# A change to a kernel

A Trainium2 kernel in raw Bass. Each change is traced through the code before it is run; then its result is given, and at the end why.

## The inputs

From the reference program:

~~~python
kernel_name = 'mk_seq_postln_d1_jaxref_r4_b46bf4'
~~~

The reference program's inputs, by name, type and shape:

~~~text
L0_attn_x: float32 [2, 2048, 256]
L0_attn_w_qkv: float32 [768, 256]
L0_attn_w_o: float32 [256, 256]
L0_attn_ln1_g: float32 [256]
L0_attn_ln1_b: float32 [256]
L0_attn_ln2_g: float32 [256]
L0_attn_ln2_b: float32 [256]
L0_attn_mlp_w1: float32 [1024, 256]
L0_attn_mlp_b1: float32 [1024]
L0_attn_mlp_w2: float32 [256, 1024]
L0_attn_mlp_b2: float32 [256]
L0_ffn_wqkv: float32 [2, 256, 1536]
L0_ffn_q_scale: float32 [2, 64]
L0_ffn_k_scale: float32 [2, 64]
L0_ffn_wo: float32 [2, 512, 256]
L0_ffn_ln_g: float32 [2, 256]
L0_ffn_ln_b: float32 [2, 256]
L0_ffn_w1: float32 [2, 256, 1364]
L0_ffn_b1: float32 [2, 1364]
L0_ffn_w2: float32 [2, 682, 256]
L0_ffn_b2: float32 [2, 256]
~~~

## The kernel

This version passes the check below. Parts that the changes do not touch are left out, as marked.

~~~python
from contextlib import ExitStack
import concourse.bass as bass
import numpy as np
from concourse import mybir
F32 = mybir.dt.float32
F32R = mybir.dt.float32r
I32 = mybir.dt.int32
ALU = mybir.AluOpType
ACT = mybir.ActivationFunctionType
AX = mybir.AxisListType
P = 128
B, SEQ, D = 2, 2048, 256
TOK = B * SEQ
NCH = TOK // P
U = 4
ITERS = NCH // U
KD = D // P
GT = 4 * P
NGRP = TOK // GT
LAYERS = 2
EPS = 1e-5
RING = 4
SPLIT = 8
VRING = 4
MASKED = -1.0e30
BIG = 3.0e38
class Attention:
    def __init__(self, heads, dim, rows, row_step):
        self.NH, self.DH = heads, dim
        self.NP = heads // 2
        self.R = rows
        self.RS = row_step
        self.HPT = P // row_step
        self.NT = heads // self.HPT
        self.OC = heads * dim
        self.KO = self.OC // P
        self.QKV = 3 * self.OC
        self.WCOLS = KD * self.QKV + self.KO * D
    def head(self, p, i):
        row, tiles = p % self.HPT, 2 * (p // self.HPT)
        return (tiles + i) * self.HPT + row
ATT_A = Attention(heads=16, dim=16, rows=48, row_step=64)
ATT_B = Attention(heads=8, dim=64, rows=64, row_step=64)
class Mlp:
    def __init__(self, hidden, gated, turns, z_banks, first_z_banks, early):
        self.H, self.gated = hidden, gated
        self.TURNS, self.Y = turns, turns[2:6]
        self.Z, self.FIRST_Z = z_banks, first_z_banks
        self.EARLY = early
        self.NF = -(-hidden // P)
        self.rows = [min(P, hidden - P * f) for f in range(self.NF)]
        self.FULL = hidden // P * P
        self.REST = hidden - self.FULL
        self.LAST = 64 + self.REST
        self.IN = 2 * self.FULL + self.LAST if gated else hidden
        self.WCOLS = KD * self.IN + self.NF * D
MLP_A = Mlp(4 * D, False, (0, 4, 5, 6, 7, 3), (1, 2), (0, 1), 4)
MLP_B = Mlp(int(D * 4 * 2 / 3), True, (0, 2, 6, 7, 1, 3), (4, 5), (0, 2), 2)
WA = max(ATT_A.WCOLS, ATT_B.WCOLS)
WM = max(MLP_A.WCOLS, MLP_B.WCOLS)
A_FIRST, A_LAST = -3, NCH + 2
def a_chunk(n):
    return 0 <= n < NCH
def a_batch_first(n):
    return n % (NCH // B) == 0
def a_keys(n):
    before, now = (n - 1) % 3, n % 3
    lo, hi = min(before, now), max(before, now)
    return slice(lo, hi + 1, hi - lo), (0 if now == lo else 1)
def a_round(i):
    return i // 4, i % 4
def a_steps():
    return [(s, r, 4 * s + r) for s in range(A_FIRST, A_LAST) for r in range(4)]
B_FIRST, B_LAST = -3, NCH + 2
def b_chunk(n):
    return 0 <= n < NCH
# ... lines 77 to 83 stand in the diff
    return n % 3 == 2
def b_extras(layer, n):
    return layer * (NCH - B) + (n + 1) - (n // (NCH // B) + 1)
def b_followed(n):
    return b_chunk(n + 1) and not b_batch_first(n + 1)
def b_rolls(layer, n):
    return sum(m % 3 == n % 3 and b_followed(m) for m in [*range(NCH)] * layer + [*range(n + 1)])
def b_columns(n):
    return slice(0 if b_batch_first(n) else -1, P)
def b_projected(n, part):
    return [(1, 2, 5), (3, 4, 6)][n][part] if n < 2 else 3 * n + (2, 1, 3)[part]
def b_steps():
    return range(B_FIRST, B_LAST)
def build(nc, io):
    x_state = nc.dram_tensor("x_state", ((LAYERS + 1) * TOK, D), F32, kind="Internal").ap()
    x_state_sh = nc.dram_tensor("x_state_sh", ((LAYERS + 1) * (TOK + P), P), F32, kind="Internal").ap()
    x_extra = nc.dram_tensor("x_extra", (LAYERS * NCH, 8, P), F32, kind="Internal").ap()
    x_mid = nc.dram_tensor("x_mid", (TOK, D), F32, kind="Internal").ap()
    x_mid_sh = nc.dram_tensor("x_mid_sh", (TOK + P, P), F32, kind="Internal").ap()
    ctx = ExitStack()
    with ctx:
        def sbuf(name, shape, dt=F32, at=ctx):
            return at.enter_context(nc.sbuf_tensor(name, shape, dt))
        def sem(name):
            return ctx.enter_context(nc.semaphore(name))
        psum = ctx.enter_context(nc.psum_tensor("psum", [P, 8, 512], F32))
        bank = [psum[:, i, :] for i in range(8)]
        work = bank[0:3]
        scores = bank[3:5]
        probs_t = bank[5:7]
        heads_out = bank[7]
        w_raw = sbuf("w_raw", [P, max(WA, WM)])
        wa_hi, wa_lo = sbuf("wa_hi", [P, WA], F32R), sbuf("wa_lo", [P, WA], F32R)
        wm_hi, wm_lo = sbuf("wm_hi", [P, WM], F32R), sbuf("wm_lo", [P, WM], F32R)
        ident = sbuf("ident", [P, P])
        zero_row = sbuf("zero_row", [P, 2, P])
        minus_half = sbuf("minus_half", [P, 16])
        vec_a = sbuf("vec_a", [P, 16])
        vec_b = sbuf("vec_b", [P, 16])
        row_b2 = sbuf("row_b2", [P, D])
        g_in = [sbuf(f"g_in{i}", [P, 4, 3, P]) for i in range(2)]
        g_z = sbuf("g_z", [P, 4, D])
        warm = sbuf("warm", [P, 1])
        f_stats = sbuf("f_stats", [P, 4, 6])
        f_mv = sbuf("f_mv", [P, 4, 2])
        f_ve = sbuf("f_ve", [P, 4])
        f_rstd = sbuf("f_rstd", [P, 4])
        g_stats = sbuf("g_stats", [P, 4, 6])
        g_mv = sbuf("g_mv", [P, 4, 2])
        g_ve = sbuf("g_ve", [P, 4])
        g_rstd = sbuf("g_rstd", [P, 4])
        g_h32 = sbuf("g_h32", [P, KD, GT])
        g_h_hi, g_h_lo = sbuf("g_h_hi", [P, KD, GT], F32R), sbuf("g_h_lo", [P, KD, GT], F32R)
        y_out = sbuf("y_out", [P, 2, D])
        x_in = sbuf("x_in", [P, U, 2, P])
        x_res = sbuf("x_res", [P, 2, D])
        b_h_hi, b_h_lo = sbuf("b_h_hi", [P, 2, D], F32R), sbuf("b_h_lo", [P, 2, D], F32R)
        h_hi, h_lo = b_h_hi[:, 0, :], b_h_lo[:, 0, :]
        a_o_hi, a_o_lo = b_h_hi[:, 1, :], b_h_lo[:, 1, :]
        mask = sbuf("mask", [P, 2 * P])
# ... lines 144 to 153 left out
        b_probs = sbuf("b_probs", [P, 2, 4, 1 + P], at=b_ctx)
        bp_now, bp_before = [sbuf(n, [P, 2, 4, P], at=b_ctx) for n in ("bp_now", "bp_before")]
        extra_t = sbuf("extra_t", [8, P], at=b_ctx)
# ... lines 157 to 215 left out
        SA = sems("a", """load0 load1 load2 load3 res0 res1 store0 store1 params phase_set
            ln_step ln_rstd z_ready xt_ready h32_ready h_hi h_lo
            projected v_copied qk_hi qk_lo stack_t kt_copied qt_copied
            scores_ready max_ready exp_ready pt_ready pt_copied select_ready pv_done head_copied
            out_steps o_ready o_hi o_lo y_ready""")
        SB = sems("b", """load0 load1 load2 load3 res0 res1 store0 store1 params
            xt_ready h_hi h_lo projected v_copied q_squared k_squared norm2_part norm2_ready rnorm_ready
            rope_ready q_parts k_parts q_rot k_rot qk_t kt_hi qt_hi kt_copied qt_copied
            scores_ready max_ready exp_ready pt_ready pt_copied select_ready extra_ready extra_copied extra_saved extra before_ready roll0 roll1 roll2 kt_twice pv_done
# ... lines 225 to 242 left out
        def sp_attention_a(sp):
# ... lines 244 to 253 left out
            sp.dma_start(ident[:], io["ident"]).then_inc(consts_loaded, 16)
# ... lines 255 to 280 left out
        def sp_attention(sp, layer, opening=False):
# ... lines 282 to 302 left out
            def save_extra(n):
                sp.wait_ge(S["extra_copied"], b_extras(layer, n))
                sp.dma_start(x_extra[g0 + n], extra_t[:]).then_inc(S["extra_saved"], 16)
# ... lines 306 to 350 left out
        def sp_mlp(sp, c, S, layer, opening=False):
# ... lines 352 to 451 left out
        def pe_attention_a(pe):
            c, S = ATT_A, SA
            W0, W1, W2, O = bank[0], bank[1], bank[2], bank[3]
# ... lines 455 to 458 left out
            def transpose_z(m):
# ... lines 460 to 464 left out
                for k in range(KD):
                    mm = nc.tensor.transpose(W2[:, k * P:k * P + P], z[:, k * P:k * P + P], ident[:])
# ... lines 467 to 486 left out
            def transpose_tiles(out, stack, half):
                src = stack[:].rearrange("p h s d -> p (h s d)").bitcast(F32)
                for i in range(4):
                    t = 4 * half + i
                    mm = nc.tensor.transpose(out[:, i * P:i * P + P], src[:, t * P:t * P + P], ident[:])
# ... lines 492 to 504 left out
            def scores(n, r):
# ... lines 506 to 509 left out
                if i >= 2:
                    pe.wait_ge(S["exp_ready"], i - 1)
                pair, now = a_keys(n)
                for j in range(2):
                    for b in range(2):
                        t, rows = 2 * r + j, slice(64 * b, 64 * b + 48)
                        out = bank[4 + 2 * (i % 2) + b][:, j * 256:j * 256 + 256].rearrange("p (a k) -> p a k", a=2)
# ... lines 517 to 522 left out
            def transpose_probs(i):
                n, r = a_round(i)
                pe.wait_ge(S["exp_ready"], i + 1)
# ... lines 526 to 533 left out
                for k in range(4):
                    mm = nc.tensor.transpose(W2[:, k * P:k * P + P], a_probs[:, i % 2, k, :], ident[:])
# ... lines 536 to 550 left out
            def transpose_heads(n):
# ... lines 552 to 555 left out
                for r in range(4):
                    mm = nc.tensor.transpose(W2[:, r * P:r * P + P], head_t[:, r * P:r * P + P], ident[:])
                mm.then_inc(S["out_steps"], 1)
            def transpose_o(n):
# ... lines 560 to 563 left out
                for k in range(KD):
                    mm = nc.tensor.transpose(W1[:, k * P:k * P + P], a_o[:, k * P:k * P + P], ident[:])
# ... lines 566 to 608 left out
            pe.wait_ge(S["exp_ready"], 4 * NCH)
# ... lines 610 to 616 left out
        def pe_attention(pe, layer, opening=False):
            c, S, g0 = ATT_B, SB, layer * NCH
            W0, W1, W2, O = bank[0], bank[2], bank[1], bank[3]
            mlp, behind = mlp_behind(layer)
            early = [bank[i] for i in mlp.Z]
# ... lines 622 to 625 left out
            def transpose_x(n):
                pe.wait_ge(S[f"load{n % U}"], b_load_count(layer, n))
                if n == 2:
                    pe.wait_ge(S["v_copied"], g0 + 1)
                    if layer > 0:
                        pe.wait_ge(behind["y_added"], 4 * NGRP * layer - 1)
                if n == 3:
                    pe.wait_ge(S["h_lo"], g0 + 3)
                if n > 3:
                    pe.wait_ge(S["v_copied"], g0 + n - 1)
                    pe.wait_ge(S["r_copied"], g0 + n - 3)
                src = x_in[:, n % U, :, :].rearrange("p a d -> p (a d)")
                out = early[0][:, n * D:n * D + D] if n < 2 else W2
                for k in range(KD):
                    mm = nc.tensor.transpose(out[:, k * P:k * P + P], src[:, k * P:k * P + P], ident[:])
                mm.then_inc(S["xt_ready"], 1)
            def project(n, part, out):
                for k in range(KD):
                    mm = product3(out[:], b_h_hi[:, n % 2, k * P:k * P + P], b_h_lo[:, n % 2, k * P:k * P + P],
                                  wqkv_hi[:, k, part * 512:part * 512 + 512], wqkv_lo[:, k, part * 512:part * 512 + 512],
                                  k == 0, k == KD - 1)
                mm.then_inc(S["projected"], 1)
            def project_q(n):
                if n == 0:
                    pe.wait_ge(wa_split, (layer + 2) * SPLIT)
                if n < 2:
                    pe.wait_ge(S["h_hi"], g0 + n + 1)
                    pe.wait_ge(S["h_lo"], g0 + n + 1)
                if n >= 2:
                    pe.wait_ge(S["qt_copied"], g0 + n - 1)
                project(n, 0, W0 if n else early[0])
            def project_k(n):
                if n >= 2:
                    pe.wait_ge(S["h_hi"], g0 + n + 1)
                    pe.wait_ge(S["h_lo"], g0 + n + 1)
                    pe.wait_ge(S["kt_copied"], g0 + n - 1)
                elif n == 1:
                    pe.wait_ge(S["k_squared"], g0 + 1)
                project(n, 1, W1 if n else early[1])
            def project_v(n):
                if n == 0:
                    pe.wait_ge(S["q_squared"], g0 + 1)
                elif n == 1:
                    pe.wait_ge(behind["y_added"], 4 * NGRP * max(layer, 1))
                else:
                    pe.wait_ge(S["h_lo"], g0 + min(n + 2, NCH))
                if n >= 3:
                    pe.wait_ge(S["r_copied"], g0 + n - 2)
                project(n, 2, (early[0], O, W2)[min(n, 2)])
            def transpose_rotated(n, i):
                pe.wait_ge(S[["q_rot", "k_rot"][i]], g0 + n + 1)
                pe.wait_ge(S[["q_squared", "k_squared"][i]], g0 + min(n + 2, NCH))
                out = (W0, W1)[i]
                for t in range(4):
                    mm = nc.tensor.transpose(out[:, t * P:t * P + P], rot[i][:, t * P:t * P + P], ident[:])
                mm.then_inc(S["qk_t"], 1)
            def scores(n, r):
                i = 2 * (g0 + n) + r
                if r == 0:
                    pe.wait_ge(S["kt_copied"], g0 + n + 1)
                    pe.wait_ge(S["qt_copied"], g0 + n + 1)
                    if n > 0 and b_twice(n - 1):
# ... lines 688 to 694 stand in the diff
                    t = 2 * r + j
                    outs = []
                    for b in range(2):
                        out = bank[4 + 2 * r + b][:, j * 256:j * 256 + 256].rearrange("p (a k) -> p a k", a=2)
                        outs.append(out[:, 1, :] if b_batch_first(n) else out)
                    for q, k, first, last in ((q_t_hi, k_t_hi, True, False), (q_t_hi, k_t_lo, False, False),
                                              (q_t_lo, k_t_hi, False, True)):
                        for b in range(2):
                            rows = slice(64 * b, 64 * b + 64)
                            mm = nc.tensor.matmul(outs[b], q[rows, t, :], k[rows, t, at, :], start=first, stop=last)
                mm.then_inc(S["scores_ready"], 1)
            def transpose_probs(n, r):
                i = 2 * (g0 + n) + r
                pe.wait_ge(S["exp_ready"], i + 1)
                for k in range(4):
                    mm = nc.tensor.transpose(bank[4 + 2 * r][:, k * P:k * P + P], b_probs[:, r, k, 1:1 + P], ident[:])
# ... lines 711 to 717 stand in the diff
                pe.wait_ge(S["select_ready"], i + 1)
                if r == 0:
                    pe.wait_ge(S["v_copied"], g0 + max(n + 1, 2))
                    if n > 0:
                        pe.wait_ge(S["o_scaled"], g0 + n)
                blocks = [(v_tok[n % 3], bp_now)]
                if not b_batch_first(n):
                    blocks.insert(0, (v_roll[(n - 1) % 2], bp_before))
                    pe.wait_ge(S["extra"], 16 * b_extras(layer, n))
                    pe.wait_ge(S[f"roll{(n - 1) % 3}"], 32 * b_rolls(layer, n - 1))
                for j in range(2):
                    t = 2 * r + j
                    for of, probs_of in blocks:
                        for b in range(2):
                            rows, h = slice(64 * b, 64 * b + 64), 2 * t + b
                            mm = nc.tensor.matmul(O[rows, t * P:t * P + P], of[:, h * 64:h * 64 + 64],
                                                  probs_of[:, r, 2 * b + j, :], start=(of is blocks[0][0]), stop=(of is blocks[-1][0]),
                                                  tile_position=(0, 64 * b))
                mm.then_inc(S["pv_done"], 1)
            def spread_inverse(n):
                pe.wait_ge(S["inv_wide"], g0 + n + 1)
                pe.wait_ge(S["v_copied"], g0 + min(n + 3, NCH))
                if n == NCH - 2:
                    pe.wait_ge(S["y_ready"], g0 + NCH - 3)
                if n == NCH - 1:
                    pe.wait_ge(S["r_copied"], g0 + n)
                for t in range(4):
                    mm = nc.tensor.transpose(W2[:, t * P:t * P + P], b_inv_wide[:, t * P:t * P + P], ident[:])
                mm.then_inc(S["inv_spread"], 1)
            def out_project(n):
                if n == NCH - 4:
                    pe.wait_ge(S["r_copied"], g0 + NCH - 2)
                elif n == NCH - 3:
                    pe.wait_ge(S["kt_copied"], g0 + NCH)
# ... lines 752 to 758 stand in the diff
                    mm = product3(bank[b_out(n)][:, 0:D], b_o_hi[:, k * P:k * P + P], b_o_lo[:, k * P:k * P + P],
                                  wo_hi[:, k, :], wo_lo[:, k, :], k == 0, k == c.KO - 1)
                mm.then_inc(S["wo_ready"], 1)
            if opening == 1:
                transpose_x(0)
                transpose_x(1)
                return
            if opening == 2:
                project_q(0)
                project_k(0)
                return
            if opening == 3:
                project_q(1)
                project_k(1)
                return
            for s in b_steps():
                if b_chunk(s):
                    scores(s, 0)
                    scores(s, 1)
                if b_chunk(s - 1):
                    values(s - 1, 0)
                    values(s - 1, 1)
                    spread_inverse(s - 1)
                if s == NCH + 1:
                    pe.wait_ge(S["pt_copied"], 2 * (g0 + NCH))
                    pe_mlp(pe, MLP_B, MB, layer, opening=1)
                if s == NCH - 1:
                    out_project(s - 2)
                if b_chunk(s + 2) and s + 2 > 1:
                    project_k(s + 2)
                if b_chunk(s) and s > 0:
                    transpose_probs(s, 0)
                if b_chunk(s + 2) and s + 2 > 1:
                    project_q(s + 2)
                if b_chunk(s + 3) and s + 3 > 2:
                    transpose_x(s + 3)
                if s == 0:
                    transpose_probs(s, 0)
                if s == NCH - 2:
                    out_project(s - 2)
                if b_chunk(s) and not b_batch_first(s):
                    transpose_extra(s)
                if b_chunk(s):
                    transpose_probs(s, 1)
                if s == NCH - 1:
                    pe.wait_ge(S["kt_copied"], g0 + NCH)
                    pe.wait_ge(S["qt_copied"], g0 + NCH)
                    pe.wait_ge(S["y_ready"], g0 + NCH - 2)
                    pe_mlp(pe, MLP_B, MB, layer, opening="z")
                if b_chunk(s + 1):
                    transpose_rotated(s + 1, 1)
                    transpose_rotated(s + 1, 0)
                if s == -1:
                    transpose_x(2)
                if b_chunk(s - 2) and s not in (NCH - 2, NCH - 1):
                    out_project(s - 2)
                if s == NCH:
                    pe_mlp(pe, MLP_B, MB, layer, opening=0)
                if b_chunk(s + 2):
                    project_v(s + 2)
# ... lines 819 to 821 left out
        def hidden_bank(c, f, part=0):
            return bank[c.TURNS[(2 * f + part if c.gated else f) % 6]]
        def z_bank(c, t, k):
            return bank[(c.FIRST_Z if t % NGRP == 0 else c.Z)[k]]
        B_LOWS = [("u_lo_dve", 1), ("u_lo_pool", 1), ("u_lo_dve", 2), ("u_lo_pool", 2), ("u_lo_pool", 3), ("u_lo_dve", 3)]
        def pe_mlp(pe, c, S, layer, opening=None):
# ... lines 828 to 831 left out
            y_banks = [[bank[i] for i in c.Y[0:2]], [bank[i] for i in c.Y[2:4]]]
            def transpose_z(t, banks):
                pe.wait_ge(S["z_ready"], t + 1)
                for k in range(KD):
                    for i in range(4):
                        mm = nc.tensor.transpose(bank[banks[k]][:, i * P:i * P + P], g_z[:, i, k * P:k * P + P], ident[:])
# ... lines 838 to 931 left out
        def dve_attention_a(v):
            c, S = ATT_A, SA
            W0, W1, W2 = bank[0], bank[1], bank[2]
# ... lines 935 to 1036 left out
        def dve_attention(v, layer, opening=False):
            c, S, g0 = ATT_B, SB, layer * NCH
            W0, W1, W2, O = bank[0], bank[2], bank[1], bank[3]
# ... lines 1040 to 1088 left out
                    nc.vector.copy_predicated(at[:, :, P:2 * P], not_yet[:].bitcast(I32).unsqueeze(1).to_broadcast([P, 4, P]),
                                              low[:].unsqueeze(2).to_broadcast([P, 4, P])).then_inc(S["max_ready"], 1)
                else:
                    nc.vector.copy_predicated(at[:, :, P + 1:2 * P],
                                              not_yet[:, 1:P].bitcast(I32).unsqueeze(1).to_broadcast([P, 4, P - 1]),
                                              at[:, :, 0:P - 1]).then_inc(S["max_ready"], 1)
                v.wait_ge(S["max_ready"], 3 * i + 1)
                nc.vector.tensor_reduce(top[:, r, :], at[:, :, P + b_columns(n).start:2 * P], AX.X, ALU.max).then_inc(
                    S["max_ready"], 1)
                v.wait_ge(S["max_ready"], 3 * i + 2)
                if r == 0:
                    v.wait_ge(S["rnorm_ready"], g0 + n + 1)
                nc.vector.scalar_tensor_tensor(neg_max[:, r, :].rearrange("p (b j) -> p b j", b=2),
                                               top[:, r, :].rearrange("p (b j) -> p b j", b=2), -1.0,
                                               rnorm[:, n % 3, 4 * r:4 * r + 4].rearrange("p (j b) -> p b j", b=2),
                                               ALU.mult, ALU.mult).then_inc(S["max_ready"], 1)
            def invert_sums(n):
                v.wait_ge(S["exp_ready"], 2 * (g0 + n) + 2)
                if g0 + n > 0:
                    v.wait_ge(S["inv_wide"], g0 + n)
                nc.vector.reciprocal(b_inv[:], row_sum[:, n % 2, :]).then_inc(S["inv_ready"], 1)
            def scale_o(n):
                v.wait_ge(S["r_copied"], g0 + n + 1)
                v.wait_ge(S["pv_done"], 2 * (g0 + n) + 2)
                if g0 + n > 0:
                    v.wait_ge(S["o_lo"], g0 + n)
                nc.vector.tensor_tensor(b_o[:], O[:], b_inv_t[:], ALU.mult).then_inc(S["o_scaled"], 1)
            def o_low(n):
                v.wait_ge(S["o_hi"], g0 + n + 1)
                if n > 0:
                    v.wait_ge(S["wo_ready"], g0 + n)
                nc.vector.tensor_tensor(b_o_lo[:], b_o[:], b_o_hi[:].bitcast(F32), ALU.subtract).then_inc(S["o_lo"], 1)
            def add_residual(n):
                v.wait_ge(S["wo_ready"], g0 + n + 1)
                v.wait_ge(S[f"res{n % 2}"], 16 * ((g0 + n) // 2 + 1))
                v.wait_ge(S[f"store{n % 2}"], 32 + 32 * ((g0 + n) // 2))
                nc.vector.tensor_tensor(y_out[:, n % 2, :], bank[b_out(n)][:, 0:D], x_res[:, n % 2, :], ALU.add).then_inc(S["y_ready"], 1)
            if opening == 1:
                v.wait_ge(S["h_hi"], g0 + 2)
                nc.vector.tensor_tensor(b_h_lo[:].rearrange("p n d -> p (n d)"), bank[mlp_behind(layer)[0].Z[0]][:],
                                        b_h_hi[:].rearrange("p n d -> p (n d)").bitcast(F32), ALU.subtract).then_inc(S["h_lo"], 2)
                return
            if opening == 2:
                norms(0, 1)
                norms(0, 0)
                rotate_q(0)
                rotate_first_k()
                return
            if opening == 3:
                norms(1, 1)
                scale_k(0)
                norms(1, 0)
                return
            if opening == 4:
                if layer == 0:
                    v.wait_ge(MA["f_sum"], NGRP)
                else:
                    v.wait_ge(MB["f_sum"], layer * NGRP)
                return
            for s in b_steps():
# ... lines 1149 to 1154 stand in the diff
                if b_chunk(s + 1) and s + 1 > 0:
                    rotate_q(s + 1)
                if s == 0:
                    scale_k(s + 1)
                    h_low(s + 3)
                    dve_mlp(v, *mlp_behind(layer), None if layer == 0 else layer - 1, opening="finish")
                if b_chunk(s + 1) and s + 1 > 1:
                    scale_k(s + 1)
                if b_chunk(s - 1):
                    scale_o(s - 1)
                if s == NCH - 1:
                    dve_mlp(v, MLP_B, MB, layer, opening=1)
                    invert_sums(s)
                if s == NCH - 2:
# ... lines 1169 to 1176 stand in the diff
                    norms(s + 2, 0)
                if b_chunk(s) and s != NCH - 1:
                    invert_sums(s)
                if s == NCH - 1:
                    dve_mlp(v, MLP_B, MB, layer, opening=2)
                    dve_mlp(v, MLP_B, MB, layer, opening=3)
                if b_chunk(s + 1):
                    k_t_low(s + 1)
                    q_t_low(s + 1)
                if s == -1:
                    h_low(2)
                    dve_mlp(v, *mlp_behind(layer), None if layer == 0 else layer - 1, opening="finish_stats")
                if b_chunk(s - 2) and s not in (NCH - 2, NCH - 1):
                    add_residual(s - 2)
        def rotate(engine, i, n, done):
            x = qk[i][:, n % 2, :].rearrange("p (h d) -> p h d", d=64)
            half = 32
            def table(a, lo, hi):
                return rope[:, a, lo:hi].unsqueeze(1).to_broadcast([P, 8, hi - lo])
            engine.tensor_tensor(cos_part[i][:].rearrange("p (h d) -> p h d", d=64), x, table(2 * i, 0, 64),
                                 ALU.mult).then_inc(done, 1)
            s = squares[i][:, n % 2, :].rearrange("p (h d) -> p h d", d=64)
            engine.tensor_tensor(s[:, :, 0:half], x[:, :, half:64], table(2 * i + 1, 0, half), ALU.mult).then_inc(done, 1)
            engine.tensor_tensor(s[:, :, half:64], x[:, :, 0:half], table(2 * i + 1, half, 64), ALU.mult).then_inc(done, 1)
        def m_load_count(c, t, slot):
            per = 16 if c is MLP_A else 48
            return (t - slot) * (per // 2) + per
        def dve_mlp(v, c, S, layer, opening=None):
            vec = vec_a if c is MLP_A else vec_b
            g0c = 4 if c is MLP_A else 0
            def ln_in(slot, i):
                return g_in[slot][:, i, 0:2, :].rearrange("p a d -> p (a d)")
            def norm_stats(t, slot):
                v.wait_ge(S[f"load{slot}"], m_load_count(c, t, slot))
                for i in range(4):
                    ins = nc.vector.bn_stats(g_stats[:, i, :], ln_in(slot, i))
                ins.then_inc(S["stats"], 1)
                v.wait_ge(S["stats"], 3 * t + 1)
                for i in range(4):
                    ins = nc.vector.bn_aggr(g_mv[:, i, :], g_stats[:, i, :])
                ins.then_inc(S["stats"], 1)
                v.wait_ge(S["stats"], 3 * t + 2)
                nc.vector.tensor_scalar_add(g_ve[:], g_mv[:, :, 1], EPS).then_inc(S["stats"], 1)
            def normalize(t, slot):
                v.wait_ge(S["rstd"], t + 1)
                for i in range(4):
                    ins = nc.vector.tensor_scalar(g_z[:, i, :], ln_in(slot, i), g_mv[:, i, 0:1],
                                                  g_rstd[:, i:i + 1], ALU.subtract, ALU.mult)
                ins.then_inc(S["z_ready"], 1)
            def gain_bias(t):
                v.wait_ge(S["xt_ready"], t + 1)
                for k in range(KD):
                    nc.vector.tensor_scalar(g_h32[:, k, :], z_bank(c, t, k)[:], vec[:, g0c + k:g0c + k + 1],
                                            vec[:, g0c + 2 + k:g0c + 3 + k], ALU.mult, ALU.add).then_inc(S["h32_ready"], 1)
            def h_low(t):
                v.wait_ge(S["h_hi"], t + 1)
                nc.vector.tensor_tensor(g_h_lo[:, 1, :], g_h32[:, 1, :], g_h_hi[:, 1, :].bitcast(F32),
                                        ALU.subtract).then_inc(S["h_lo"], 1)
            def value(t, f):
                r = c.rows[f]
# ... lines 1237 to 1254 left out
            def add_product(t, slot, half):
# ... lines 1256 to 1260 left out
                for i in range(2 * half, 2 * half + 2):
                    y = bank[c.Y[i]]
# ... lines 1263 to 1367 left out
        def split_high(a, raw, hi, loaded, hi_done, cols, i, before):
            a.wait_ge(loaded, before * 16 + 16)
            at = piece(cols, i)
            nc.scalar.activation(hi[:, at], raw[:, at], ACT.Copy).then_inc(hi_done, 1)
        def act_attention_a(a):
            c, S = ATT_A, SA
            W0, W1, W2, O = bank[0], bank[1], bank[2], bank[3]
            def h_high(m):
# ... lines 1376 to 1378 left out
                nc.scalar.activation(h_hi, h32[:], ACT.Copy).then_inc(S["h_hi"], 1)
            def split_qk_high(n):
# ... lines 1381 to 1385 left out
                for i, scale, out in ((0, -c.DH ** -0.5, q_stack[:, :, 0:2, :]), (1, 1.0, k_stack[:, :, 0:3:2, :])):
                    src = W0[:, i * 256:i * 256 + 256].rearrange("p (h d) -> p h d", d=c.DH)
                    nc.scalar.activation(out, src.unsqueeze(2).to_broadcast([P, c.NH, 2, c.DH]), ACT.Copy,
                                         scale=scale).then_inc(S["qk_hi"], 1)
            def copy_v(n):
# ... lines 1391 to 1393 left out
                nc.scalar.activation(v_aug[:, n % VRING, :, 0:16], W1[:, 0:256].rearrange("p (h d) -> p h d", d=16),
                                     ACT.Copy).then_inc(S["v_copied"], 1)
            def copy_k_t(n, half):
# ... lines 1397 to 1399 left out
                nc.scalar.activation(k_t[:, 4 * half:4 * half + 4, n % 3, :], W0[:].rearrange("p (t q) -> p t q", q=P),
                                     ACT.Copy).then_inc(S["kt_copied"], 1)
            def exponentials(i):
# ... lines 1403 to 1407 left out
                for k in range(4):
                    b, j = k // 2, k % 2
                    at = j * 256 + now * P
                    ins = nc.scalar.activation(a_probs[:, i % 2, k, :], bank[4 + 2 * (i % 2) + b][:, at:at + P], ACT.Exp,
                                               bias=a_neg_max[:, n % 2, r, k:k + 1], scale=-1.0)
                ins.then_inc(S["exp_ready"], 1)
            def copy_probs(i):
# ... lines 1415 to 1418 left out
                nc.scalar.activation(p_now[:, r, :, :].rearrange("p h q -> p (h q)"), W2[:], ACT.Copy).then_inc(S["pt_copied"], 1)
            def copy_heads(n):
# ... lines 1421 to 1423 left out
                nc.scalar.activation(head_t, O[:], ACT.Copy).then_inc(S["head_copied"], 1)
            def o_high(n):
                a.wait_ge(S["out_steps"], 3 * n + 2)
                if n > 0:
                    a.wait_ge(S["out_steps"], 3 * n)
                nc.scalar.activation(a_o_hi, W1[:, 0:D], ACT.Copy).then_inc(S["o_hi"], 1)
            for s, r, i in a_steps():
# ... lines 1431 to 1442 left out
                if r == 0:
                    if a_chunk(s - 2):
                        o_high(s - 2)
# ... lines 1446 to 1453 left out
                if r == 3 and a_chunk(s + 2):
                    h_high(s + 2)
                if (s, r) == (NCH - 1, 3):
                    act_mlp(a, MLP_A, MA, None, opening=True)
        def act_attention(a, layer, opening=False):
            c, S, g0 = ATT_B, SB, layer * NCH
            W0, W1, W2 = bank[0], bank[2], bank[1]
            early = [bank[i] for i in mlp_behind(layer)[0].Z]
            def h_high(n):
                a.wait_ge(S["xt_ready"], g0 + n + 1)
                a.wait_ge(S["projected"], 3 * g0 + b_projected(n - 2, 2))
                nc.scalar.activation(b_h_hi[:, n % 2, :], W2[:, 0:D], ACT.Copy).then_inc(S["h_hi"], 1)
            def copy_qk(n, i):
                rotated, squared = (("q_rot", "q_squared"), ("k_parts", "k_squared"))[i]
                a.wait_ge(S["projected"], 3 * g0 + b_projected(n, i))
                if g0 + n >= 2:
                    a.wait_ge(S[rotated], (1, 4)[i] * (g0 + n - 1))
                src = (W0, W1)[i] if n else early[i]
                nc.scalar.activation(qk[i][:, n % 2, :], src[:], ACT.Copy)
                nc.scalar.activation(squares[i][:, n % 2, :], src[:], ACT.Square).then_inc(S[squared], 1)
            def copy_v(n):
                a.wait_ge(S["projected"], 3 * g0 + b_projected(n, 2))
                if n >= 3:
                    a.wait_ge(S["pv_done"], 2 * (g0 + n - 3) + 2)
                    if b_followed(n - 3):
                        a.wait_ge(S[f"roll{n % 3}"], 32 * b_rolls(layer, n - 3))
                nc.scalar.activation(v_tok[n % 3][:], (early[0], bank[3], W2)[min(n, 2)][:], ACT.Copy).then_inc(S["v_copied"], 1)
            def k_t_high(n):
                a.wait_ge(S["qk_t"], 2 * (g0 + n) + 1)
                if n >= 3:
                    a.wait_ge(S["scores_ready"], 2 * (g0 + n - 2) + 2)
                nc.scalar.activation(k_t_hi[:, :, b_slot(n), :], W1[:].rearrange("p (t q) -> p t q", q=P), ACT.Copy).then_inc(
                    S["kt_hi"], 1)
            def q_t_high(n):
                a.wait_ge(S["qk_t"], 2 * (g0 + n) + 2)
                if n >= 1:
                    a.wait_ge(S["scores_ready"], 2 * (g0 + n - 1) + 2)
                nc.scalar.activation(q_t_hi[:], W0[:].rearrange("p (t q) -> p t q", q=P), ACT.Copy).then_inc(S["qt_hi"], 1)
            def exponentials(n, r):
                i = 2 * (g0 + n) + r
                a.wait_ge(S["max_ready"], 3 * i + 3)
                if n > 0:
                    a.wait_ge(S["pt_ready"], i - 1)
                c0 = b_columns(n).start
                for b in range(2):
                    for j in range(2):
                        src = bank[4 + 2 * r + b][:, j * 256 + P + c0:j * 256 + 2 * P]
                        h = 4 * r + 2 * j + b
                        ins = nc.scalar.activation(b_probs[:, r, 2 * b + j, 1 + c0:1 + P], src, ACT.Exp,
                                                   bias=neg_max[:, r, 2 * b + j:2 * b + j + 1], scale=rnorm[:, n % 3, h:h + 1],
                                                   accum_out=row_sum[:, n % 2, h:h + 1])
                ins.then_inc(S["exp_ready"], 1)
            def copy_probs(n, r):
                i = 2 * (g0 + n) + r
                a.wait_ge(S["pt_ready"], i + 1)
                if n > 0:
                    a.wait_ge(S["pv_done"], i - 1)
                nc.scalar.activation(bp_now[:, r, :, :].rearrange("p k q -> p (k q)"), bank[4 + 2 * r][:], ACT.Copy).then_inc(
                    S["pt_copied"], 1)
            def copy_extra(n):
# ... lines 1514 to 1520 stand in the diff
                    a.wait_ge(zero_rows_stored, layer * 32 + 16)
                if g0 + n > 0:
                    a.wait_ge(S["inv_spread"], g0 + n)
                nc.scalar.activation(b_inv_wide[:].rearrange("p (h d) -> p h d", d=64),
                                     b_inv[:].unsqueeze(2).to_broadcast([P, 8, 64]), ACT.Copy).then_inc(S["inv_wide"], 1)
            def copy_spread(n):
                a.wait_ge(S["inv_spread"], g0 + n + 1)
                if g0 + n > 0:
                    a.wait_ge(S["o_scaled"], g0 + n)
                nc.scalar.activation(b_inv_t[:], W2[:], ACT.Copy).then_inc(S["r_copied"], 1)
            def o_high(n):
                a.wait_ge(S["o_scaled"], g0 + n + 1)
                if g0 + n > 0:
                    a.wait_ge(S["wo_ready"], g0 + n)
                nc.scalar.activation(b_o_hi[:], b_o[:], ACT.Copy).then_inc(S["o_hi"], 1)
            if opening == 1:
                a.wait_ge(S["xt_ready"], g0 + 2)
                nc.scalar.activation(b_h_hi[:].rearrange("p n d -> p (n d)"), early[0][:], ACT.Copy).then_inc(S["h_hi"], 2)
                return
            if opening == 2:
                if layer == 0:
                    a.wait_ge(MA["fin_ready"], NGRP - 1)
                else:
                    a.wait_ge(MB["fin_ready"], layer * NGRP - 1)
                copy_qk(0, 0)
                copy_qk(0, 1)
                copy_qk(1, 0)
                copy_qk(1, 1)
                nc.scalar.activation(warm[:], minus_half[:, 0:1], ACT.Exp)
                return
            for s in b_steps():
                if b_chunk(s + 1):
                    copy_v(s + 1)
                if b_chunk(s):
                    exponentials(s, 0)
                    exponentials(s, 1)
                if b_chunk(s - 1):
                    copy_spread(s - 1)
                if s == 0:
                    h_high(s + 3)
                if b_chunk(s):
                    copy_probs(s, 0)
# ... lines 1563 to 1570 stand in the diff
                    copy_probs(s, 1)
                if b_chunk(s + 3) and s + 3 > 3:
                    h_high(s + 3)
                if b_chunk(s + 1):
                    k_t_high(s + 1)
                    q_t_high(s + 1)
                if s == -1:
# ... lines 1578 to 1583 stand in the diff
                    split_high(a, w_raw, wm_hi, wm_loaded, wm_hi_done, MLP_B.WCOLS, (s - 4) // 2, layer + 1)
        def wa_pieces(layer, t):
            return range(2 * t - 2, 2 * t) if next_layer(layer) < LAYERS and 1 <= t <= SPLIT // 2 else ()
        def act_mlp(a, c, S, layer, opening=False):
            vec, b0 = (vec_a, 8) if c is MLP_A else (vec_b, 10)
            def h_high(t):
                a.wait_ge(S["h32_ready"], t * KD + KD)
                nc.scalar.activation(g_h_hi[:], g_h32[:], ACT.Copy).then_inc(S["h_hi"], 1)
            def gates(t, f):
                r = c.rows[f]
                if c.gated:
                    a.wait_ge(S["in_ready"], t * (2 * c.NF - 1) + 2 * f + 1)
                    if f >= RING:
                        a.wait_ge(S["hid_ready"], t * c.NF + (f - RING + 1))
                else:
                    a.wait_ge(S["in_ready"], t * c.NF + (f + 1))
                    if f >= RING:
                        a.wait_ge(S["u_lo_dve"], t * c.NF + (f - RING + 1))
                rows = slice(0, P) if r == P else slice(64, 64 + r)
                nc.scalar.activation(gate[f % RING][0:r, :], hidden_bank(c, f)[rows, :], ACT.Gelu,
                                     bias=vec[rows, b0 + f:b0 + f + 1]).then_inc(S["gate_ready"], 1)
            def high(t, f):
                r = c.rows[f]
                src = hid if c.gated else gate
                a.wait_ge(S["hid_ready"] if c.gated else S["gate_ready"], t * c.NF + (f + 1))
                nc.scalar.activation(u_hi[0:r, f, :], src[f % RING][0:r, :], ACT.Copy).then_inc(S["u_hi"], 1)
            def group(t, more, pieces):
                overlap = not more and next_layer(layer) < LAYERS
                if overlap:
                    act_attention(a, next_layer(layer), opening=1)
                gates(t, 0)
                for f in range(c.NF):
                    if f + 1 < c.NF:
                        gates(t, f + 1)
                    high(t, f)
                    if f < len(pieces):
                        split_high(a, w_raw, wa_hi, wa_loaded, wa_hi_done, ATT_B.WCOLS, pieces[f], 1 if layer is None else layer + 2)
                if more:
                    h_high(t + 1)
                if overlap:
                    act_attention(a, next_layer(layer), opening=2)
            base = 0 if layer is None else layer * NGRP
            if opening:
                h_high(base)
                return
            for t in range(NGRP):
                group(base + t, t + 1 < NGRP, wa_pieces(layer, t))
        @block.scalar
        def _(a):
            act_attention_a(a)
            act_mlp(a, MLP_A, MA, None)
            for layer in range(LAYERS):
                act_attention(a, layer)
                act_mlp(a, MLP_B, MB, layer)
        def pool_attention_a(pool):
            S = SA
            def inverse_std(m):
                pool.wait_ge(S["ln_step"], 3 * m + 3)
                if m > 0:
                    pool.wait_ge(S["z_ready"], m)
                nc.gpsimd.tensor_tensor(rstd[:], var_eps[:], minus_half[:, 0:1], ALU.pow).then_inc(S["ln_rstd"], 1)
# ... lines 1645 to 1673 left out
        def pool_attention(pool, layer, opening=False):
# ... lines 1675 to 1692 left out
            def inverse_norms(n):
                if n >= 3:
                    pool.wait_ge(S["k_rot"], g0 + n - 2)
                    pool.wait_ge(S["exp_ready"], 2 * (g0 + n - 2))
# ... lines 1697 to 1732 left out
        def pool_mlp(pool, c, S, layer, opening=None):
# ... lines 1734 to 1847 left out
def kernel(L0_attn_x, L0_attn_w_qkv, L0_attn_w_o, L0_attn_ln1_g, L0_attn_ln1_b, L0_attn_ln2_g, L0_attn_ln2_b,
# ... lines 1849 to 1860 left out
    data = {
# ... lines 1862 to 1878 left out
        "ident": np.eye(P, dtype=np.float32),
# ... lines 1880 to 1889 left out
~~~

## The check

Each version is built for the chip and then run in the instruction-level simulator with its race detector on. The run must end, and the outputs must be finite and agree with the reference within bounds. A version can fail by a data race, a semaphore race, a deadlock, NaN or inf, wrong values, a read of memory that it has not written, or a refusal by the build. The simulator fills memory that was never written with NaN and refuses most reads of bytes that still belong to an earlier tile. The race detector takes semaphore waits and drains, with what follows from them, as order. Queue order serves between TensorE's matmuls and transposes, except in the row-tile case below; on another engine it does not order a compute instruction's write after an earlier compute instruction's read, whatever the distance. It also counts as data races, when nothing orders them, two engines on one PSUM bank and 32-partition quadrant, reads included; two matmuls from different row tiles of one tiling mode into one bank and quadrant; and two Pool instructions in which different Q7 cores both read or both write the same 16 partitions, the cores being counted from each operand's start partition. A wait on an engine's compute instruction covers its earlier compute instructions. Most reads of SBUF or PSUM bytes last written under another tensor's name are refused, padding included.

## Change 1, to the kernel above

~~~diff
--- before.py
+++ after.py
@@ -77,7 +77,7 @@
 def b_batch_first(n):
     return n % (NCH // B) == 0
 def b_out(n):
-    return {NCH - 4: 1, NCH - 3: 2, NCH - 1: 4}.get(n, 5)
+    return {NCH - 4: 1, NCH - 3: 2, NCH - 2: 5, NCH - 1: 4}.get(n, 7)
 def b_slot(n):
     return 1 + n % 3
 def b_twice(n):
@@ -688,7 +688,7 @@
                         pe.wait_ge(S["kt_twice"], 32 * (layer * (NCH // 3) + n // 3))
                 if n > 0:
                     pe.wait_ge(S["pt_copied"], i - 1)
-                if n > 2 and r == 0:
+                if n > 2 and r == 1:
                     pe.wait_ge(S["y_ready"], g0 + n - 2)
                 at = b_slot(n) if b_batch_first(n) else slice(b_slot(n) - 1, b_slot(n) + 1)
                 for j in range(2):
@@ -711,7 +711,7 @@
                 mm.then_inc(S["pt_ready"], 1)
             def transpose_extra(n):
                 pe.wait_ge(S["exp_ready"], 2 * (g0 + n) + 2)
-                nc.tensor.transpose(bank[7][0:8, 0:P], b_probs[:, :, :, 0].rearrange("p r k -> p (r k)"), ident[:]).then_inc(
+                nc.tensor.transpose(bank[5][0:8, 0:P], b_probs[:, :, :, 0].rearrange("p r k -> p (r k)"), ident[:]).then_inc(
                     S["extra_ready"], 1)
             def values(n, r):
                 i = 2 * (g0 + n) + r
@@ -752,7 +752,7 @@
                 elif n == NCH - 1:
                     pe.wait_ge(S["pt_copied"], 2 * (g0 + NCH) - 1)
                 else:
-                    pe.wait_ge(S["exp_ready"], 2 * (g0 + min(n + 2, NCH - 1)) + 1)
+                    pe.wait_ge(S["exp_ready"], 2 * (g0 + min(n + 2, NCH - 1)) + 2)
                 pe.wait_ge(S["o_hi"], g0 + n + 1)
                 pe.wait_ge(S["o_lo"], g0 + n + 1)
                 for k in range(c.KO):
@@ -1149,6 +1149,8 @@
                 if b_chunk(s):
                     maxima(s, 0)
                     maxima(s, 1)
+                if b_chunk(s - 2):
+                    o_low(s - 2)
                 if s == NCH - 1:
                     dve_mlp(v, MLP_B, MB, layer, opening=0)
                     add_residual(s - 2)
@@ -1169,8 +1171,6 @@
                     add_residual(s - 2)
                 if b_chunk(s + 2) and s + 2 > 1:
                     norms(s + 2, 1)
-                if b_chunk(s - 1):
-                    o_low(s - 1)
                 if b_chunk(s + 3) and s + 3 > 3:
                     h_low(s + 3)
                 if b_chunk(s + 2) and s + 2 > 1:
@@ -1514,7 +1514,7 @@
                 a.wait_ge(S["extra_ready"], b_extras(layer, n))
                 if b_extras(layer, n) > 1:
                     a.wait_ge(S["extra_saved"], 16 * b_extras(layer, n) - 16)
-                nc.scalar.activation(extra_t[:], bank[7][0:8, 0:P], ACT.Copy).then_inc(S["extra_copied"], 1)
+                nc.scalar.activation(extra_t[:], bank[5][0:8, 0:P], ACT.Copy).then_inc(S["extra_copied"], 1)
             def widen_inverse(n):
                 a.wait_ge(S["inv_ready"], g0 + n + 1)
                 if n == 0:
@@ -1563,8 +1563,6 @@
                 if b_chunk(s + 2) and s + 2 > 1:
                     copy_qk(s + 2, 1)
                     copy_qk(s + 2, 0)
-                if b_chunk(s - 1):
-                    o_high(s - 1)
                 if b_chunk(s) and not b_batch_first(s):
                     copy_extra(s)
                 if b_chunk(s):
@@ -1578,6 +1576,8 @@
                     h_high(2)
                 if b_chunk(s):
                     widen_inverse(s)
+                if b_chunk(s - 1):
+                    o_high(s - 1)
                 if s == NCH - 1:
                     act_mlp(a, MLP_B, MB, layer, opening=True)
                 if 4 <= s < 4 + 2 * SPLIT and s % 2 == 0:
~~~

### Trace

1. Hunks in order.
   - `b_out`: outputs 0..NCH-5 move from bank 5 to bank 7. NCH-4, NCH-3, NCH-2 and NCH-1 stay on banks 1, 2, 5 and 4.
   - `scores`: the `y_ready` wait moves from r=0 (banks 4, 5) to r=1 (banks 6, 7).
   - `transpose_extra`: output moves from bank 7 to bank 5.
   - `out_project`, else branch: `exp_ready` threshold goes from +1 to +2.
   - DVE: `o_low(s-2)` is added after `maxima`, and `o_low(s-1)` later in the step is removed.
   - `copy_extra` reads bank 5.
   - ACT: `o_high(s-1)` moves from before `copy_extra` to after `widen_inverse`.

2. Bank 7, writer `out_project(n)` at PE step s=n+2. NCH = 4096/128 = 32, so the first is n=0 at s=2 and the last is n=27 at s=29. Could it overwrite scores still in use? `scores(s,1)` with b=1 writes bank 4+2+1=7. DVE maxima touch it, then `exponentials(s,1)` reads it. The wait for n=0 in layer 0 is `exp_ready >= 2*2+2 = 6`, the increment of `exponentials(2,1)`, which itself waits `max_ready >= 3*5+3`. Both readers are finished. The old +1 would have covered only r=0, so the raised threshold fits bank 7.

3. Next writer of bank 7: `scores(s+1,1)`. For n=3 the wait is `y_ready >= g0+1`, the increment of `add_residual(0)`, which reads bank 7 at DVE step 2. For n=30 it is g0+28, `add_residual(27)`, the last bank-7 output. The guard `n > 2` matches, since scores 0..2 precede any output of that layer. `scores(0,1)` of layer 1 meets the MLP's use of bank 7. `project_v(1)`, earlier on PE, waits on `y_added` for the whole MLP, and that is untouched.

4. Bank 5, writer `transpose_extra(s)`. It waits `exp_ready >= 2*(g0+s)+2`. `exponentials(s,0)` read bank 5 earlier on ACT, and the maxima precede it through `max_ready`. No regular output lives in bank 5 any longer until n=30, so no DVE read of bank 5 can be pending. The output is 8 partitions by 128 fp32 columns, inside one bank, written by a transpose as before and read by ACT at the same extent.

5. Can `scores(s+1,0)`, which also writes bank 5, overtake `copy_extra(s)`? Its `pt_copied >= i-1` is 2*(g0+s)+1, met by `copy_probs(s,0)`. ACT issues that before `copy_extra(s)`, so this wait does not cover the read. But r=0 also waits `kt_copied >= g0+s+2`, which is `k_t_low(s+1)` on DVE. On ACT, `k_t_high(s+1)` follows `copy_extra(s)` and `copy_probs(s,1)` in step s. The body of `k_t_low` is left out. Yet `scores` reads `k_t_hi`, written by ACT, with `kt_copied` and `qt_copied` as its only printed waits for the new chunk, so in the passing code the chain of one of them already has to carry `kt_hi`. That later ACT instruction covers `copy_extra(s)`, and the suspicion closes. The same holds where s+1 is batch-first, since the wait is unconditional.

6. The last extra is s=31. Next on bank 5 is `out_project(30)` at PE step 32. It waits `o_hi >= g0+31`, `o_high(30)` on ACT step 31, which now sits after `copy_extra(31)` in that step. Its `exp_ready` value is 2*(g0+31)+2. The bank is free, and the move of `o_high` is what gives this order.

7. Waits lost at r=0: did the earlier `y_ready` protect anything else? Banks 4 and 5 now hold only scores, transposed probabilities and extras. `copy_probs(n-1,0)`, which reads bank 4, is covered by `pt_copied`. Outputs 28 and 29 in banks 1 and 2 have their own waits: `spread_inverse(30)` waits `y_ready` g0+29, and the opening "z" waits g0+30. Both are unchanged.

8. `o_low(n)` now runs at DVE step n+2 and `o_high(n)` at ACT step n+1. Could `scale_o(s-1)` overwrite `b_o` too soon? It waits `o_lo >= g0+s-1`, the increment of `o_low(s-2)`, placed earlier in the same DVE step. `o_low(s-2)` waited for `o_hi`, so ACT's read is finished too. First trip: s=1 does `scale_o(0)` and `o_high(0)`; s=2 does `o_low(0)`, then `scale_o(1)`. `b_o_hi` and `b_o_lo` are still guarded by `wo_ready`.

9. Is there a cycle? At middle step s, `out_project(s-2)` needs `o_hi` from ACT step s-1 and `o_lo` from DVE step s, right after `maxima(s)`, whose scores PE has already issued. `o_high(s-1)` at the end of ACT step s needs `wo_ready` from `out_project(s-2)` and `scale_o(s-1)`. Before `out_project(s-2)` PE needs ACT only up to `copy_probs`, `copy_qk` and the exponentials, which precede `o_high(s-1)`. `widen_inverse(s)` needs `invert_sums(s)`, which no longer stands behind an `o_hi` wait in that step. No loop appears.

10. The end. At s=30, `out_project(28)` needs `o_high(28)` from ACT step 29 and `o_low(28)` from DVE step 30, ahead of `add_residual(28)`. At s=31, `out_project(29)` needs `o_low(29)`, issued just after maxima(31) and ahead of `dve_mlp(opening=0)`. At s=32, `o_low(30)` precedes `scale_o(31)`. At s=33 (B_LAST-1), `o_low(31)` precedes `add_residual(31)`, with `o_high(31)` from ACT step 32. Every chunk gets one call of each. Most of the MLP opening bodies are left out; `o_high(30)` stands before `act_mlp(opening=True)` and depends on `scale_o(30)`, which precedes DVE openings 1 to 3.

11. Order lost by the moves: on ACT, `copy_extra`, `copy_probs`, `h_high`, `k_t_high` and `q_t_high` carry their own printed waits. On DVE, `o_low(s-1)` no longer lends its `o_hi` wait to `h_low(s+3)` and `norms(s+2,0)`. Their bodies are left out, but `b_h_hi` for s+3 is written by `h_high`, after the old `o_high`, so the old wait never supplied that order. `norms(s+2,1)` already ran ahead of it. For q, `copy_qk(s+2,0)` preceded the old `o_high`, so only an unseen missing `q_squared` wait could hurt, and nothing printed suggests that.

12. Legality: ACT and PE use PSUM as before, and the Trainium skill (PSUM) asks for guarding by bank and quadrant, which steps 2 to 6 show. The riskiest new access is `copy_extra(s)` on bank 5 against `scores(s+1,0)`, closed by `pe.wait_ge(S["kt_copied"], g0 + n + 1)`. No fault has been found, and the forecast is a pass. The residual doubt lies in the omitted DVE and SP bodies.

Verdict before the run: it passes the check (chance of passing: 86 in 100).

### Result

The version passed the check. It also gave the right result on a Trainium2 chip.

## Why change 1 passed

A near version deadlocked:

~~~text
DeadlockException: Deadlock detected!
simulate(): machine quiescent with 45 timeline(s) still parked — deadlock:
  core 0 I-10876: parked on SemWait { wait: SyncWait { sync_type: semaphore, id: 198, ant_name: Some("b_o_lo"), wait_mode: sem_ge_imm, wait_value: Some(30), wait_reg: None }, receive_overhead_ns: 29 }
  core 0 I-10896:
~~~

From that version to this one:

~~~diff
--- before.py
+++ after.py
@@ -1150,4 +1150,6 @@
                     maxima(s, 0)
                     maxima(s, 1)
+                if b_chunk(s - 2):
+                    o_low(s - 2)
                 if s == NCH - 1:
                     dve_mlp(v, MLP_B, MB, layer, opening=0)
@@ -1161,6 +1163,4 @@
                 if b_chunk(s + 1) and s + 1 > 1:
                     scale_k(s + 1)
-                if b_chunk(s - 2):
-                    o_low(s - 2)
                 if b_chunk(s - 1):
                     scale_o(s - 1)
~~~

The easiest place to break was DVE step s = NCH-1 = 31. There `add_residual(s - 2)` waits `S["wo_ready"]` >= g0+30, the increment of `out_project(29)`. PE first waits there `pe.wait_ge(S["o_lo"], g0 + n + 1)`, also g0+30, which only `o_low(29)` on DVE supplies. So `o_low(29)` must stand ahead of that `add_residual`.

The passing version puts `o_low(s - 2)` right after `maxima(s, 1)`, before `if s == NCH - 1:`. The near version has it after `scale_k(s + 1)`, behind `add_residual(29)`: DVE waits for PE and PE for DVE.

The message shows a wait on `b_o_lo` with value 30, which fits `out_project(29)` in layer 0. The link to I-10876 is likely, since the text names no engine and is cut off; `scale_o(30)` waits for the same value but stands behind the blocked DVE instruction.

The Trainium skill (PSUM) gives the rule: VectorE's queue is strict FIFO, so an instruction cannot pass an earlier blocked one. On bank 7 the swap holds through `exp_ready` +2 and the r=1 `y_ready` wait.

The trace in hindsight. The forecast was right. Step 10 decided it: `o_low(29)` "issued just after maxima(31) and ahead of `dve_mlp(opening=0)`", and so ahead of `add_residual(29)`.

Step 7 is false in "Banks 4 and 5 now hold only scores, transposed probabilities and extras": `b_out` puts outputs 30 and 31 in banks 5 and 4, after the last scores of the layer. Step 6 is false in "the move of `o_high` is what gives this order": `spread_inverse(31)`, earlier on PE, already waits `inv_wide` g0+32, and `widen_inverse(31)` follows `copy_extra(31)` on ACT. Step 9 is false in "which no longer stands behind an `o_hi` wait in that step": `o_low(s-2)`, ahead of `invert_sums(s)` in DVE step s, waits `o_hi` g0+s-1. No loop follows, since `o_high(s-2)` stands in ACT step s-1.

Steps 5, 10 and 11 leaned on left-out bodies (`k_t_low`, most of the MLP openings, `h_low`, `norms`); the pass settles those doubts for the check, and the right chip result agrees.

To carry over. When a producer call is delayed by a pipeline step, check the special last steps where its consumer is issued early: on the producer's own queue it must stand before any wait on that consumer's result.
